# A change to a kernel

A Trainium2 kernel in raw Bass. Each change is traced through the code before it is run; then its result is given, and at the end why.

## The inputs

From the reference program:

~~~python
kernel_name = 'mk_gnn_preln_d4_gnn_r32_41ba97'
~~~

The reference program's inputs, by name, type and shape:

~~~text
x: float32 [3125, 128]
src: int32 [103125]
dst: int32 [103125]
edge_attr_64: float32 [103125, 64]
edge_type_100: int32 [103125]
L0_gnn_msg_w1: float32 [192, 128]
L0_gnn_msg_b1: float32 [128]
L0_gnn_msg_w2: float32 [128, 128]
L0_gnn_msg_b2: float32 [128]
L0_gnn_upd_w1: float32 [256, 128]
L0_gnn_upd_b1: float32 [128]
L0_gnn_upd_w2: float32 [128, 128]
L0_gnn_upd_b2: float32 [128]
L1_gnn_W: float32 [128, 128]
L1_gnn_attn: float32 [256]
L1_gnn_rel_emb: float32 [100, 1]
L2_gnn_W: float32 [128, 128]
L2_gnn_b: float32 [128]
L3_gnn_W_self: float32 [128, 128]
L3_gnn_b_self: float32 [128]
L3_gnn_W_neigh: float32 [128, 128]
L3_gnn_b_neigh: float32 [128]
~~~

## The kernel

This version passes the check below. Parts that the changes do not touch are left out, as marked.

~~~python
from contextlib import ExitStack
import concourse.bass as bass
from concourse import mybir
F32 = mybir.dt.float32
F16 = mybir.dt.float16
BF16 = mybir.dt.bfloat16
I32 = mybir.dt.int32
ALU = mybir.AluOpType
ACT = mybir.ActivationFunctionType
AX = mybir.AxisListType
ds = bass.ds
P = 128
D = 128
N = 3125
NT = -(-N // P)
# ... lines 16 to 38 left out
BANK = 512
# ... lines 40 to 48 left out
    def __init__(self, eng, sem, count=None):
        self.eng, self.sem, self.value = eng, sem, [0] if count is None else count
# ... lines 51 to 54 left out
def build(nc, x, src, dst, ea, et, w1, b1, w2, b2, u1, c1, u2, c2,
# ... lines 56 to 60 left out
    with ExitStack() as top:
        def tsb(name, shape, dt=F32):
            return top.enter_context(nc.sbuf_tensor(name, shape, dt))
        def sem(name):
            return top.enter_context(nc.semaphore(name))
        X = tsb("X", [P, NT, D])
        H = tsb("H", [P, NT, D])
        HT = tsb("HT", [P, NP])
        ident = tsb("ident", [P, P])
# ... lines 70 to 75 left out
        ones = tsb("ones", [P, P])
# ... lines 77 to 80 left out
        S = tsb("S", [P, NT + 1, D + 1])
# ... lines 82 to 92 left out
        def msb(name, shape, dt=F32):
            return mid.enter_context(nc.sbuf_tensor(name, shape, dt))
# ... lines 95 to 101 left out
        with ExitStack() as srt:
            def sb(name, shape, dt=F32):
                return srt.enter_context(nc.sbuf_tensor(name, shape, dt))
# ... lines 105 to 121 left out
            with ExitStack() as ctx:
# ... lines 123 to 126 left out
                def fb(name, shape, dt=F32):
                    return ctx.enter_context(nc.sbuf_tensor(name, shape, dt))
# ... lines 129 to 163 left out
                s_ld = sem("p_weights")
                s_pd = sem("p_padding")
                s_z = sem("p_zero_row")
# ... lines 167 to 170 left out
                s_mm = sem("p_counted")
# ... lines 172 to 183 left out
                def _(sp):
                    sp.wait_ge(s_pd, 4)
                    for k, a in enumerate((dst, src, et)):
                        av = a[0:(P - 1) * EC].rearrange("(p c) -> p c", c=EC)
                        sp.dma_start(raw[0:PW, k, :], av[0:PW, :]).then_inc(s_ix, 16)
                        sp.dma_start(raw[PW:P - 1, k, :], av[PW:P - 1, :]).then_inc(s_ix, 16)
                        sp.dma_start(raw[P - 1:P, k, 0:ER], a[(P - 1) * EC:E].rearrange("(p c) -> p c", p=1)).then_inc(s_ix, 16)
                    sp.wait_ge(s_z, 2)
                    with sp.Fori(0, CLEARED) as n:
                        sp.dma_start(zv[ds(n, 1)].squeeze(0), zrow[:].rearrange("p k w -> p (k w)")).then_inc(s_zd, 16)
                @block.scalar
                def _(act):
                    act.wait_ge(s_pd, 4)
                    act.dma_start(X[:, 0:NT - 1, :], x[0:(NT - 1) * P, :].rearrange("(t p) d -> p t d", p=P)).then_inc(s_xl, 16)
                    act.dma_start(X[0:NR, NT - 1, :], x[(NT - 1) * P:N, :]).then_inc(s_xl, 16)
                    for to, fr in ((wl["w1a"], w1[0:P, :]), (wl["w2"], w2), (wl["u1a"], u1[0:P, :]),
# ... lines 200 to 202 left out
                        act.dma_start(to if to.shape[0] == ED else to[:], fr).then_inc(s_ld, 16)
                    for name, fr in (("b1", b1), ("bs", bs), ("bn", bn)):
                        act.dma_start(brow[name][:], fr.rearrange("(a d) -> a d", a=1)).then_inc(s_ld, 16)
                    act.dma_start(c1col[:], c1.rearrange("(d a) -> d a", a=1)).then_inc(s_ld, 16)
                    act.dma_start(b2col[:], b2.rearrange("(d a) -> d a", a=1)).then_inc(s_ld, 16)
                    act.dma_start(c2bc[:], c2.partition_broadcast(P)).then_inc(s_ld, 16)
                    with nc.allow_non_contiguous_dma(reason="the attention vector as two columns"):
                        act.dma_start(at[:], attn.rearrange("(a d) -> d a", a=2)).then_inc(s_ld, 16)
                    act.dma_start(relt[:], rel.rearrange("r a -> a r").partition_broadcast(P).rearrange("p a r -> p (a r)")).then_inc(s_ld, 16)
                    act.wait_ge(s_ln["stats"], 1)
                    nc.scalar.activation(rstd[:], mv[:, :, 1], ACT.Sqrt, bias=eps[:, 0:1]).then_inc(s_ln["root"], 1)
                    act.wait_ge(s_ln["stats"], 2)
                    for t in range(NT):
                        nc.scalar.activation(H[:, t, :], X[:, t, :], ACT.Relu, bias=nbias[:, t:t + 1],
                                             scale=rstd[:, t:t + 1]).then_inc(s_ln["h"], 1)
                    act.wait_ge(s_con, 4)
                    for n in range(NS):
                        a, b = n * 5, min(n * 5 + 5, NCH)
                        hv = hist[:, n % 2, 0:20 * NT].rearrange("p (h x) -> p h x", x=4 * NT)
                        act.wait_ge(s_mm, n + 1)
                        nc.scalar.activation(runs[:, a:b, 0:3 * NT], hv[:, 0:b - a, 0:3 * NT], ACT.Copy)
                        nc.scalar.activation(runs[0:QP, a:b, 3 * NT:4 * NT], hv[0:QP, 0:b - a, 3 * NT:4 * NT],
                                             ACT.Copy).then_inc(s_hc, 1)
# ... lines 226 to 234 left out
                def _(pool):
# ... lines 236 to 238 left out
                    nc.gpsimd.memset(zrow[:], 0.0).then_inc(s_z, 1)
                    pool.wait_ge(s_z, 1)
                    nc.gpsimd.memset(zrow[:, :, D:D + 2], -1.0).then_inc(s_z, 1)
                    line(iota25[:], [[1, NT]])
                    line(iota32[:], [[1, QP]])
                    nc.gpsimd.memset(ident[:], 0.0).then_inc(s_pc, 1)
# ... lines 245 to 261 left out
                    nc.gpsimd.tensor_copy(identh[:], ident[:]).then_inc(s_con, 1)
                @block.vector
                def _(dve):
                    link = Chain(dve, s_ch)
                    lnk = Chain(dve, s_ln["chain"])
                    def onehots(n):
                        if n >= 2:
                            dve.wait_ge(s_mm, n - 1)
# ... lines 270 to 276 left out
                    nc.vector.memset(X[:, NT - 1, :], 0.0).then_inc(s_pd, 1)
# ... lines 278 to 301 left out
                    nc.vector.scalar_tensor_tensor(nbias[:], mv[:, :, 0], -1.0, rstd[:],
                                                   ALU.mult, ALU.mult).then_inc(s_ln["stats"], 1)
# ... lines 304 to 355 left out
                    dve.wait_ge(s_ld, 16 * 19)
# ... lines 357 to 364 left out
                    dve.wait_ge(s_ld, 16 * 19)
# ... lines 366 to 393 left out
                def _(pe):
# ... lines 395 to 404 left out
                    for n in range(NS):
# ... lines 406 to 413 left out
                        last.then_inc(s_mm, 1)
# ... lines 415 to 422 left out
                    pe.wait_ge(s_ld, 16 * 19)
                    for k in range(2):
                        nc.tensor.transpose(wt[:, k, :], wraw[k][:], ident[:]).then_inc(s_w, 1)
# ... lines 426 to 429 left out
                    nc.tensor.transpose(hist[:, 0, P:2 * P], wl["W1"][:], ident[:]).then_inc(s_w, 1)
# ... lines 431 to 448 left out
            with ExitStack() as ctx:
                def sb2(name, shape, dt=F32):
                    return ctx.enter_context(nc.sbuf_tensor(name, shape, dt))
                def pb2(name, shape, dt=F32):
                    return ctx.enter_context(nc.psum_tensor(name, shape, dt))
# ... lines 454 to 521 left out
                def load_last(eng, i, b, h, n):
                    c0 = (P - 1) * EC + (i * 2 + h) * CH
                    eng.dma_start(ef[P - 1:P, b, h, 0:n, :], ea[ds(c0, n), :].unsqueeze(0)).then_inc(s_row[b][h], 16)
                @block.sync
                def _(sp):
                    with sp.Fori(CLEARED, TT // ZR) as n:
                        sp.dma_start(zv[ds(n, 1)].squeeze(0), zrow[:].rearrange("p k w -> p (k w)")).then_inc(s_zd, 16)
                    whole = ER // CH // 2
                    even = whole // 2 * 2
                    with sp.Fori(1, even // 2) as m:
                        for b in range(2):
                            for h in range(2):
                                sp.wait_ge(s_te, (m * 2 + b - 2) * PAIRS + (MEET + 1, PAIRS)[h])
                                load(sp, m * 2 + b, b, h)
                                load_last(sp, m * 2 + b, b, h, CH)
                    for i in range(even, BODIES):
                        for h in range(2):
                            sp.wait_ge(s_te, (i - 2) * PAIRS + (MEET + 1, PAIRS)[h])
                            load(sp, i, i % 2, h)
                            n = min(CH, ER - (i * 2 + h) * CH)
                            if n > 0:
                                load_last(sp, i, i % 2, h, n)
                            else:
                                load_last(sp, 0, i % 2, h, 1)
                @block.scalar
                def _(act):
# ... lines 548 to 556 left out
                    def turned(i, h, first):
# ... lines 558 to 562 left out
                        nc.scalar.activation(ohT[0:QP, h, 3, :], tq[0:QP, 3, :], ACT.Copy).then_inc(s_ot, 1)
                    def projected(i, q):
                        act.wait_ge(s_q, i * PAIRS + q + 1)
                        nc.scalar.activation(rowv[:, 2 * q:2 * q + 2, 0:D], pe_q[:, q % 2, 0:2 * D].rearrange("p (c d) -> p c d", d=D),
                                             ACT.Copy).then_inc(s_cq, 1)
                    def indices(i, h, first):
# ... lines 569 to 574 left out
                        nc.scalar.activation(rows[:, h, :, D + 2:D + 3].squeeze(2), relc[:, h, :], ACT.Copy).then_inc(s_idx, 1)
                    def step(i, first, final):
                        for q in range(PAIRS):
                            act.wait_ge(s_te, i * PAIRS + q + 1)
                            nc.scalar.activation(eT[:, q % 2, :], pe_t[:, q % 2, 0:P], ACT.Copy).then_inc(s_ce, 1)
# ... lines 580 to 597 left out
                def _(dve):
# ... lines 599 to 633 left out
                    def places(i, h):
# ... lines 635 to 644 left out
                        nc.vector.tensor_tensor(junkL[:], lk[:, 0:CH * NT].rearrange("p (c d) -> p c d", d=NT), ohD[:, h, :, :],
                                                ALU.mult).then_inc(s_lc, 1)
                        dve.wait_ge(s_lc, 3 * n + 1)
                        nc.vector.tensor_reduce(look[:, h, :], junkL[:], AX.X, ALU.add).then_inc(s_lc, 1)
# ... lines 649 to 675 left out
                def _(pe):
# ... lines 677 to 750 left out
                def _(pool):
                    nc.gpsimd.memset(ef[:], 0.0).then_inc(s_pad, 1)
                    nc.gpsimd.memset(rows[:], 0.0).then_inc(s_pad, 1)
                    pool.wait_ge(s_zd, 16 * (TT // ZR))
                    def step(i):
                        for k in range(K):
                            h, c = k // CH, k % CH
                            if c == 0:
                                pool.wait_ge(s_idx, i * 2 + h + 1)
                                pool.wait_ge(s_pos, i * 2 + h + 1)
                            if c in (0, 4, 8):
                                pool.wait_ge(s_cq, i * PAIRS + NEED[h][c // 4])
                                pool.sem_inc(s_go, 1)
                            pool.indirect_dma_start(
                                sortd, bass.IndirectOffsetOnAxis(ap=posi[:, h, c:c + 1], axis=0),
                                rows[:, h, c, :], None).then_inc(s_sc[h], 16)
                    step(0)
                    with pool.Fori(1, BODIES) as i:
                        step(i)
                    for h in range(2):
                        pool.wait_ge(s_sc[h], 16 * CH * BODIES)
        with ExitStack() as ctx:
            def sb(name, shape, dt=F32):
                return ctx.enter_context(nc.sbuf_tensor(name, shape, dt))
            def pb(name, shape, dt=F32):
                return ctx.enter_context(nc.psum_tensor(name, shape, dt))
# ... lines 777 to 832 left out
            def _(sp):
                def step(i, k):
                    n = i * RING + k
                    rows = loads(nc, mybir.EngineType.SP, tilei[0:1, 2, ds(n * G, G)], DUMMY + SUMS * G - 1)
                    for j in range(G):
                        sp.wait_ge(s_acc, n * G + j + 1)
                        sp.dma_start(ar[:, ds(rows[j], P, NT), :].rearrange("a p c -> p a c"),
                                     acc[:, k % SUMS, j, :].rearrange("p (a c) -> p a c", a=2)).then_inc(s_w[k % SUMS], 16)
                for r in range(RING // 2):
                    load(sp, r, r)
                with sp.Fori(0, LOOPS) as i:
                    for k in range(RING):
                        step(i, k)
                for p in range(SUMS):
                    sp.wait_ge(s_w[p], 16 * G * (LOOPS * RING // SUMS))
            @block.gpsimd
            def _(pool):
# ... lines 850 to 883 left out
            def _(act):
                def negative(i, k, first):
# ... lines 886 to 889 left out
                    nc.scalar.activation(excess[:, k % 2, :, :], pre[:, k % 2, :, :], ACT.Relu, scale=-0.8).then_inc(s_y, 1)
                def fields(i, r, first):
# ... lines 892 to 894 left out
                    nc.scalar.activation(low16[:, 2 * r:2 * r + 2, :], rt[:, 2 * r:2 * r + 2, :, D], ACT.Copy).then_inc(s_lf, 1)
                def step(i, k, first, final):
# ... lines 897 to 900 left out
                    nc.scalar.activation(dT[:, k % 2, :, :], pdt[:, k % 2, 0:G, :], ACT.Copy).then_inc(s_cd, 1)
# ... lines 902 to 923 left out
            def _(pe):
# ... lines 925 to 989 left out
            def _(dve):
# ... lines 991 to 1009 left out
                def collect(i, k, first, j):
# ... lines 1011 to 1019 left out
                    nc.vector.scalar_tensor_tensor(acc[:, k % SUMS, j, :], before,
                                                   keep[:, at:at + 1] if isinstance(at, int) else keep[:, ds(at, 1)],
                                                   pm[:, j // 2, j % 2, :], ALU.mult, ALU.add).then_inc(s_acc, 1)
# ... lines 1023 to 1078 left out
        HALF = [(0, 12), (12, NT)]
        assert HALF[0][1] * P % BANK == 0
        with ExitStack() as lay:
            ss = lay.enter_context(nc.sbuf_tensor("ss", [P, 5, NT], F32))
# ... lines 1083 to 1091 left out
            with ExitStack() as ctx:
                def sb(name, shape, dt=F32):
                    return ctx.enter_context(nc.sbuf_tensor(name, shape, dt))
                def pb(name, shape, dt=F32):
                    return ctx.enter_context(nc.psum_tensor(name, shape, dt))
# ... lines 1097 to 1133 left out
                def _(sp):
                    for r in range(R):
                        sp.dma_start(ab[:, r, :, :], arv[0, r, :, :, :]).then_inc(s_ab[r], 16)
                @block.gpsimd
                def _(pool):
                    pool.wait_ge(s_od, 2)
                    for c in range(NC):
                        t = tiles(c)
                        k = len(t)
                        nc.gpsimd.tensor_tensor(ODt[:, t[0]:t[0] + k, :], OD[:].unsqueeze(1).to_broadcast([NT, k, P]),
                                                ident[0:NT, t[0]:t[0] + k].unsqueeze(2).to_broadcast([NT, k, P]),
                                                ALU.mult).then_inc(s_or, 1)
                    nc.gpsimd.memset(MX[:], 0.0)
                @block.tensor
                def _(pe):
# ... lines 1149 to 1185 left out
                    nc.tensor.transpose(hp[0:NT, 0:P], S[:, 0:NT, D:D + 1].squeeze(2), ident[:]).then_inc(s_od, 1)
# ... lines 1187 to 1202 left out
                    nc.tensor.transpose(hp[0:1, 0:P], m1[:], ident[:]).then_inc(s_pe, 1)
                    pe.wait_ge(s_dv, 2)
                    nc.tensor.matmul(hp[:, P:P + 1], ones[0:1, :], m2[:], start=True, stop=True).then_inc(s_pe, 1)
                @block.scalar
                def _(act):
                    nc.scalar.activation(c02[:], c1col[:], ACT.Copy, scale=0.2).then_inc(s_c, 1)
                    act.wait_ge(s_c, 1)
                    def copy(c):
# ... lines 1211 to 1214 left out
                        nc.scalar.activation(ST[:, c % 2, 0:b - a], tp[:, c % 2, 0:b - a], ACT.Copy).then_inc(s_tc, 1)
                    def part(c):
# ... lines 1217 to 1220 left out
                        nc.scalar.activation(Y2[:, c % 2, 0:b - a], mm[:, c % 2, 0:b - a], ACT.Identity, scale=0.2,
                                             bias=c02[:, 0:1]).then_inc(s_y, 1)
                    def root(c):
# ... lines 1224 to 1226 left out
                        nc.scalar.activation(rstd[:, t[0]:t[0] + len(t)], mv[:, t[0]:t[0] + len(t), 1], ACT.Sqrt,
                                             bias=eps[:, 0:1]).then_inc(s_sq, 1)
                    def normal(c):
                        act.wait_ge(s_nb, c + 1)
                        for t in tiles(c):
                            last = nc.scalar.activation(H[:, t, :], X[:, t, :], ACT.Relu, bias=nbias[:, t:t + 1],
                                                        scale=rstd[:, t:t + 1])
# ... lines 1234 to 1247 left out
                def _(dve):
# ... lines 1249 to 1269 left out
                    def scale(c):
# ... lines 1271 to 1275 left out
                        nc.vector.scalar_tensor_tensor(nbias[:, a:b], mv[:, a:b, 0], -1.0, rstd[:, a:b],
                                                       ALU.mult, ALU.mult).then_inc(s_nb, 1)
# ... lines 1278 to 1295 left out
                    link(nc.vector.tensor_copy(ss[:, 0, :], pss[:, 0:NT, 0]))
                    nc.vector.tensor_scalar(ss[:, 1, :], ss[:, 0, :], 0.01, None, ALU.mult)
                    nc.vector.tensor_scalar(ss[:, 3, :], ss[:, 0, :], 0.99, None, ALU.mult)
                    nc.vector.tensor_scalar(ss[:, 4, :], ss[:, 0, :], -0.01, None, ALU.mult)
                    nc.vector.tensor_reduce(m1[:], ss[:, 0, :], AX.X, ALU.min).then_inc(s_dv, 1)
                    dve.wait_ge(s_pe, 2)
                    nc.vector.tensor_reduce(m2[:], hp[0:1, 0:P], AX.X, ALU.min).then_inc(s_dv, 1)
                    dve.wait_ge(s_pe, 3)
                    link(nc.vector.tensor_scalar(mn[:, 0:1], hp[:, P:P + 1], -1.0, None, ALU.add))
                    nc.vector.tensor_scalar(ss[:, 2, :], ss[:, 0, :], mn[:, 0:1], None, ALU.subtract)
            with ExitStack() as ctx:
                un = ctx.enter_context(nc.sbuf_tensor("un", [P, NT, P], F32))
                MXv = MX[:].rearrange("p (q d) -> p q d", q=NT)
                BIG = 1e30
                s_ld = s_ab
# ... lines 1311 to 1315 left out
                def _(sp):
                    def load(s, r):
                        sp.dma_start(ab[:, r, :, :], arv[0, ds(s, 1), :, :, :].squeeze(0)).then_inc(s_ld[r], 16)
                    with sp.Fori(1, NT // R) as i:
                        for r in range(R):
                            sp.wait_ge(s_un, ((i - 1) * R + r) * 2 + 2)
                            load(i * R + r, r)
                @block.scalar
                def _(act):
                    def step(i, first):
                        for r in range(R):
                            s = i * R + r
                            act.wait_ge(s_ld[r], i * 16 + 16)
                            for h, (a, b) in enumerate(HALF):
                                if not (first and r == 0):
                                    act.wait_ge(s_mx, s * 2 + h - 1)
                                act.sem_inc(s_ago, 1)
                                nc.scalar.activation(un[:, a:b, :], ab[:, r, a:b, :], ACT.Relu, bias=ss[:, 2, ds(s, 1)],
                                                     scale=-BIG).then_inc(s_un, 1)
                    step(0, True)
                    with act.Fori(1, NT // R) as i:
                        step(i, False)
                @block.vector
                def _(dve):
                    def step(s, first):
                        for h, (a, b) in enumerate(HALF):
                            dve.wait_ge(s_un, s * 2 + h + 1)
                            if not first:
                                dve.wait_ge(s_mx, s * 2 + h - 1)
                            nc.vector.scalar_tensor_tensor(MXv[:, a:b, :], un[:, a:b, :], ss[:, 2, ds(s, 1)], MXv[:, a:b, :],
                                                           ALU.subtract, ALU.min).then_inc(s_mx, 1)
                    step(0, True)
                    with dve.Fori(1, NT) as s:
                        step(s, False)
            blocks.close()
            RB = lay.enter_context(nc.sbuf_tensor("RB", [P, 2, NP], F32))
            DN = lay.enter_context(nc.sbuf_tensor("DN", [P, 2, BANK], F32))
            with ExitStack() as ctx:
# ... lines 1354 to 1356 left out
                tp = ctx.enter_context(nc.psum_tensor("x_tp", [P, 2, BANK], F32))
                pr = ctx.enter_context(nc.psum_tensor("x_pr", [2 * NT, BANK], F32))
# ... lines 1359 to 1369 left out
                def _(pe):
                    for c, (a, b) in enumerate(CUTS):
                        if c >= 2:
                            pe.wait_ge(s_r, c - 1)
                        for t in range(a // P, b // P):
                            last = nc.tensor.transpose(tp[:, c % 2, t * P - a:(t + 1) * P - a], MX[:, t * P:(t + 1) * P], ident[:])
                        last.then_inc(s_t, 1)
                    pe.wait_ge(s_m, 1)
                    nc.tensor.transpose(pr[:, 0:P], dm[:], ident[:]).then_inc(s_mt, 1)
                @block.vector
                def _(dve):
                    link = Chain(dve, s_chain, chained)
                    for c, (a, b) in enumerate(CUTS):
                        dve.wait_ge(s_t, c + 1)
                        last = nc.vector.tensor_reduce(mc[:, 0, a // P:b // P],
                                                       tp[:, c % 2, 0:b - a].rearrange("p (t d) -> p t d", d=P), AX.X, ALU.min)
# ... lines 1386 to 1388 left out
                    link(nc.vector.scalar_tensor_tensor(mc[:, 1, :], mc[:, 0, :], -1.0, sd[:], ALU.mult, ALU.add))
                    link(nc.vector.scalar_tensor_tensor(mc[:, 2, :], mc[:, 1, :], 0.01, mc[:, 1, :], ALU.mult, ALU.max))
                    nc.vector.tensor_tensor(dm[:, 0:NT], sd[:], mc[:, 2, :], ALU.subtract)
                    nc.vector.scalar_tensor_tensor(dm[:, NT:2 * NT], sd[:], 0.01, mc[:, 2, :], ALU.mult,
# ... lines 1393 to 1402 left out
                def _(act):
                    act.wait_ge(s_rd, 1)
                    nc.scalar.activation(dinv[:, 1, :], dinv[:, 2, :], ACT.Sqrt).then_inc(s_a, 1)
                @block.sync
                def _(sp):
                    sp.dma_start(bbc[:], bb2.partition_broadcast(P)).then_inc(s_l, 16)
                    sp.wait_ge(s_l, 16)
                    sp.wait_ge(s_mc, 1)
                    sp.dma_start(nodes_row.rearrange("a (t p) -> (a t) p", p=P), dT[:]).then_inc(s_b, 16)
                    sp.wait_ge(s_b, 16)
                    sp.dma_start(RB[:].rearrange("p a n -> p (a n)"),
                                 nodes_row.rearrange("a n -> (a n)").partition_broadcast(P)).then_inc(s_b, 16)
                    sp.wait_ge(s_b, 32)
            with ExitStack() as ctx:
# ... lines 1417 to 1437 stand in the diff
                RBv = RB[:].rearrange("p a (q d) -> p a q d", q=NT)
                s_ld = [sem("w_load%d" % r) for r in range(LOADS)]
# ... lines 1440 to 1446 stand in the diff
                s_tr = sem("q_rows_turned")
                s_dc = sem("q_denominators")
                s_o = sem("q_out")
                s_x = sem("q_x")
                s_st = sem("n_moments")
                s_sq = sem("n_root")
# ... lines 1453 to 1459 left out
                def shared(c):
                    return num[:, NB if c % 2 == 0 else 2, :]
                def nodes2(t):
                    return H2[:, t, :] if t < HALF[0][1] else H[:, t, :]
                @block.sync
                def _(sp):
                    for k, (h, s) in enumerate(STEPS):
# ... lines 1467 to 1473 stand in the diff
                def _(act):
                    def exp(k):
                        h, s = STEPS[k]
# ... lines 1477 to 1491 stand in the diff
                    def root(h):
                        a, b = HALF[h]
                        act.wait_ge(s_st, h + 1)
                        nc.scalar.activation(rstd[:, a:b], mv[:, a:b, 1], ACT.Sqrt, bias=eps[:, 0:1]).then_inc(s_sq, 1)
                    def nodes(c):
                        act.wait_ge(s_nb, 1 if c in GROUPS[0] else 2)
                        for t in tiles(c):
                            last = nc.scalar.activation(nodes2(t), X[:, t, :], ACT.Relu, bias=nbias[:, t:t + 1],
                                                        scale=rstd[:, t:t + 1])
                        last.then_inc(s_h, 1)
                    def turned(c):
                        a, b = CUTS[c]
                        act.wait_ge(s_ht, c + 1)
                        nc.scalar.activation(HT[:, a:b], shared(c)[:, 0:b - a], ACT.Copy).then_inc(s_hc, 1)
                    for k in range(len(STEPS)):
# ... lines 1507 to 1517 left out
                    for c in GROUPS[1]:
                        nodes(c)
                @block.vector
                def _(dve):
                    link = Chain(dve, s_chain, chained)
                    def exponent(k):
# ... lines 1524 to 1530 stand in the diff
                        h, s = STEPS[k]
                        n, r = HALF[h][1] - HALF[h][0], ROWT[h]
                        dve.wait_ge(s_e, 3 * k + 2)
# ... lines 1534 to 1556 stand in the diff
                        nc.vector.reciprocal(rden[:, a:b], rden[:, a:b]).then_inc(s_dc, 1)
                        dve.wait_ge(s_dc, h + 1)
                    def update(c):
                        dve.wait_ge(s_o, c + 1)
                        for t in tiles(c):
                            last = nc.vector.scalar_tensor_tensor(X[:, t, :], shared(c)[:, t % 4 * P:(t % 4 + 1) * P], rden[:, t:t + 1],
                                                                  X[:, t, :], ALU.mult, ALU.add)
                        last.then_inc(s_x, 1)
                        dve.wait_ge(s_x, c + 1)
                        for t in tiles(c):
                            last = nc.vector.bn_stats(stats[:, t, :], X[:, t, :])
                        link(last)
                    def moments(h):
                        for t in range(*HALF[h]):
                            last = nc.vector.bn_aggr(mv[:, t, :], stats[:, t, :])
                        last.then_inc(s_st, 1)
                    def scales(h):
                        a, b = HALF[h]
                        dve.wait_ge(s_sq, h + 1)
# ... lines 1576 to 1589 stand in the diff
                            update(0)
                        if k == NT + 9:
                            update(1)
                        if k == NT + 11:
                            update(2)
# ... lines 1595 to 1601 stand in the diff
                    moments(1)
                    scales(1)
                    for c in GROUPS[1]:
# ... lines 1605 to 1644 stand in the diff
                        pe.wait_ge(s_dc, 1 if c in GROUPS[0] else 2)
                        pe.wait_ge(s_ev, c + (2 if c in GROUPS[0] else 3))
                        if c >= 2:
                            pe.wait_ge(s_x, c - 1)
                        for t in tiles(c):
                            last = nc.tensor.matmul(shared(c)[:, t % 4 * P:(t % 4 + 1) * P], DG[:, t * P:(t + 1) * P], wl["W1"][:],
                                                    start=True, stop=True)
                        last.then_inc(s_o, 1)
                    def turn_nodes(c):
                        pe.wait_ge(s_h, c + 1)
                        if c >= 2:
                            pe.wait_ge(s_hc, c - 1)
                        for t in tiles(c):
                            last = nc.tensor.transpose(shared(c)[:, t % 4 * P:(t % 4 + 1) * P], nodes2(t), ident[:])
# ... lines 1659 to 1670 stand in the diff
                        if k in (NT + 6, NT + 7):
                            out_products(k - NT - 6)
                        if k == NT + 9:
                            out_products(2)
                        if k in (NT + 17, NT + 18, NT + 19):
                            turn_nodes(k - NT - 17)
# ... lines 1677 to 1696 left out
        def gsb(name, shape, dt=F32):
            return gat.enter_context(nc.sbuf_tensor(name, shape, dt))
        ab = gsb("gab", [P, SLOTS, SG, BANK])
        hw = gsb("ghw", [P, NT, D])
        self_ = gsb("g_own", [P, NT, D])
        AG = gsb("g_sums", [P, 2, BANK])
# ... lines 1703 to 1709 left out
        def gather_chunk(pe, num, turn, c, between):
# ... lines 1711 to 1714 left out
            for s in range(NT):
# ... lines 1716 to 1720 left out
                last = nc.tensor.matmul(num[:, c % 2, 0:b - a], hw[:, s, :], ab[:, m % SLOTS, s % SG, 0:b - a],
# ... lines 1722 to 1726 left out
        def turn_sums(pe, tn, turn, c):
# ... lines 1728 to 1731 left out
            for t in tiles(c):
                o = t % 4 * P
                last = nc.tensor.transpose(tn[:, c % 2, o:o + P], AG[:, c % 2, o:o + P], ident[:])
            last.then_inc(s_gt, 1)
        def copy_sums(act, num, turn, c):
# ... lines 1737 to 1741 left out
            nc.scalar.activation(AG[:, c % 2, 0:b - a], num[:, c % 2, 0:b - a], ACT.Copy).then_inc(s_ga, 1)
# ... lines 1743 to 1750 left out
        with ExitStack() as ctx:
            def sb(name, shape, dt=F32):
                return ctx.enter_context(nc.sbuf_tensor(name, shape, dt))
            def pb(name, shape, dt=F32):
                return ctx.enter_context(nc.psum_tensor(name, shape, dt))
            Z = sb("c_z", [P, 2, BANK])
            Q = sb("c_q", [P, 2, BANK])
            V = sb("c_v", [P, 2, BANK])
            zp = pb("c_zp", [P, 2, BANK])
            num = pb("c_num", [P, 2, BANK])
            tn = pb("c_tn", [P, 2, BANK])
            hp = pb("c_hp", [P, 2, BANK])
            s_zm = sem("c_clamped")
            s_e = sem("c_exp")
# ... lines 1765 to 1770 left out
            def _(sp):
                for m in range(NC * NSG + SLOTS):
                    if m >= SLOTS:
                        sp.wait_ge(s_gpc, m - SLOTS + 1)
                    load_piece(sp, m)
            @block.tensor
            def _(pe):
                def nodes(c):
                    pe.wait_ge(s_nh, NC + c + 1)
                    if c >= 2:
                        pe.wait_ge(s_nc, NC + c - 1)
                    for t in tiles(c):
                        o = t % 4 * P
                        last = nc.tensor.transpose(hp[:, c % 2, o:o + P], H[:, t, :], ident[:])
                    last.then_inc(s_nt, 1)
                for c in range(NC):
                    weigh(pe, zp, 0, c, "W2")
                for c in range(NC):
                    between = {}
                    if c >= 1:
                        between[4] = lambda c=c: turn_sums(pe, tn, 0, c - 1)
                    if c >= 2:
                        between[14] = lambda c=c: nodes(c - 2)
                    gather_chunk(pe, num, 0, c, between)
                turn_sums(pe, tn, 0, NC - 1)
                nodes(NC - 2)
                nodes(NC - 1)
            @block.scalar
            def _(act):
                def stationary(c):
                    act.wait_ge(s_gz, c + 1)
                    for t in tiles(c):
                        last = nc.scalar.activation(hw[:, t, :], zp[:, c % 2, t % 4 * P:(t % 4 + 1) * P], ACT.Copy,
                                                    scale=dinv[:, 0, t:t + 1])
                    last.then_inc(s_gw, 1)
                def exp(c):
                    w = CUTS[c][1] - CUTS[c][0]
                    act.wait_ge(s_zm, c + 1)
                    nc.scalar.activation(Q[:, c % 2, 0:w], Q[:, c % 2, 0:w], ACT.Exp).then_inc(s_e, 1)
                def nodes(c):
                    t = tiles(c)
                    act.wait_ge(s_mv, 2 + c + 1)
                    nc.scalar.activation(rstd[:, t[0]:t[0] + len(t)], mv[:, t[0]:t[0] + len(t), 1], ACT.Sqrt,
                                         bias=eps[:, 0:1]).then_inc(s_sq, 1)
                    act.wait_ge(s_nb, 2 + c + 1)
                    for u in t:
                        last = nc.scalar.activation(H[:, u, :], X[:, u, :], ACT.Relu, bias=nbias[:, u:u + 1],
                                                    scale=rstd[:, u:u + 1])
# ... lines 1819 to 1826 left out
            def _(dve):
# ... lines 1828 to 1834 left out
                def mish(c):
# ... lines 1836 to 1847 left out
                    dve.wait_ge(s_e, c + 1)
# ... lines 1849 to 1864 left out
                    nc.vector.scalar_tensor_tensor(nbias[:, t0:t0 + k], mv[:, t0:t0 + k, 0], -1.0, rstd[:, t0:t0 + k],
                                                   ALU.mult, ALU.mult).then_inc(s_nb, 1)
# ... lines 1867 to 1877 left out
        with ExitStack() as ctx:
            def sb(name, shape, dt=F32):
                return ctx.enter_context(nc.sbuf_tensor(name, shape, dt))
            def pb(name, shape, dt=F32):
                return ctx.enter_context(nc.psum_tensor(name, shape, dt))
            Z = sb("Z3", [P, 2, BANK])
            zp = pb("f_zp", [P, 2, BANK])
            num = pb("f_num", [P, 2, BANK])
# ... lines 1886 to 1892 left out
            def _(sp):
                for m in range(NC * NSG + SLOTS, 2 * NC * NSG):
                    sp.wait_ge(s_gpc, m - SLOTS + 1)
                    load_piece(sp, m)
                for c in range(NC):
                    sp.wait_ge(s_gx, NC + c + 1)
                    a, b = CUTS[c]
                    if c < NC - 1:
                        sp.dma_start(out[a:b, :].rearrange("(t p) d -> p t d", p=P), X[:, a // P:b // P, :]).then_inc(s_out, 16)
                    else:
                        sp.dma_start(out[a:N, :], X[0:NR, NT - 1, :]).then_inc(s_out, 16)
                sp.wait_ge(s_out, 16 * NC)
            @block.tensor
            def _(pe):
                def self_terms(c):
                    if c >= 2:
                        pe.wait_ge(s_sc, c - 1)
                    for t in tiles(c):
                        o = t % 4 * P
                        nc.tensor.matmul(sf[:, c % 2, o:o + P], HT[:, t * P:(t + 1) * P], wl["WsT"][:], start=True, stop=False)
                        last = nc.tensor.matmul(sf[:, c % 2, o:o + P], ones[0:1, :], brow["bs"][:], start=False, stop=True)
                    last.then_inc(s_sf, 1)
                for c in range(NC):
                    weigh(pe, zp, 1, c, "WnT")
                for c in range(NC):
                    between = {}
                    if c >= 1:
                        between[4] = lambda c=c: turn_sums(pe, tn, 1, c - 1)
                    if c < NC - 1:
                        between[12] = lambda c=c: self_terms(c)
                    if c == NC - 2:
                        between[20] = lambda c=c: self_terms(NC - 1)
                    gather_chunk(pe, num, 1, c, between)
                turn_sums(pe, tn, 1, NC - 1)
            @block.scalar
            def _(act):
                for c in range(NC):
                    act.wait_ge(s_gz, NC + c + 1)
                    k = len(tiles(c))
                    nc.scalar.activation(hw[:, 4 * c:4 * c + k, :].rearrange("p t d -> p (t d)"), zp[:, c % 2, 0:k * P],
                                         ACT.Copy).then_inc(s_gw, 1)
                for c in range(NC):
                    copy_sums(act, num, 1, c)
            @block.vector
            def _(dve):
# ... lines 1938 to 1980 left out
~~~

## The check

Each version is built for the chip and then run in the instruction-level simulator with its race detector on. The run must end, and the outputs must be finite and agree with the reference within bounds. A version can fail by a data race, a semaphore race, a deadlock, NaN or inf, wrong values, a read of memory that it has not written, or a refusal by the build. The simulator fills memory that was never written with NaN and refuses most reads of bytes that still belong to an earlier tile.

## Change 1, to the kernel above

~~~diff
--- before.py
+++ after.py
@@ -1417,21 +1417,19 @@
                 def sb(name, shape, dt=F32):
                     return ctx.enter_context(nc.sbuf_tensor(name, shape, dt))
                 LOADS = 3
-                DT = 4
-                ROWT = [b - a - DT for a, b in HALF]
+                DV = 4
+                ROWT = [b - a - DV for a, b in HALF]
                 NB = len(CUTS)
-                DIAG = (NB, 0)
-                DROW = ((NB - 1, P), (1, 0))
-                RW = 3 * P
+                DROW = (NB, 0)
+                RW = BANK
                 STEPS = [(h, s) for h in range(2) for s in range(NT)]
                 GROUPS = [[c for c, (a, b) in enumerate(CUTS) if lo_ * P <= a < hi_ * P] for lo_, hi_ in HALF]
                 arb = sb("arb", [P, LOADS, 2, 13, P])
                 ex = sb("ex", [P, 3, 13, P])
                 rx = sb("rx", [P, 2, 13, P])
-                tmp2 = sb("tmp2", [P, 2, max(ROWT), P])
+                tmp2 = sb("tmp2", [P, 2, 13, P])
                 H2 = sb("H2", [P, HALF[0][1], D])
-                zb = sb("zb", [1, BANK])
-                dgm = sb("dgm", [P, DT, P])
+                zb = DN[0:1, 1, :]
                 dens = sb("dens", [P, NT])
                 rden = sb("rden", [P, NT])
                 num = ctx.enter_context(nc.psum_tensor("num", [P, NB + 1, BANK], F32))
@@ -1440,7 +1438,7 @@
                 s_t = sem("w_exponents")
                 s_e = sem("w_capped_exp_diagonal")
                 s_wt = sem("w_edge_and_relation_weights")
-                s_dg = sem("w_diagonal_products")
+                s_pm = sem("w_edge_weights_by_pool")
                 s_mm = sem("w_products")
                 s_z = sem("w_zero")
                 s_ev = sem("q_sums_copied")
@@ -1467,7 +1465,7 @@
                         a, b = HALF[h]
                         if k >= LOADS:
                             sp.wait_ge(s_wt, 2 * (k - LOADS) + 2)
-                            sp.wait_ge(s_dg, k - LOADS + 1)
+                            sp.wait_ge(s_pm, k - LOADS + 1)
                         sp.dma_start(arb[:, k % LOADS, :, 0:b - a, :].rearrange("p a q d -> p a (q d)"),
                                      arv[:, s, :, a:b, :].rearrange("a p q c -> p a (q c)")).then_inc(s_ld[k % LOADS], 16)
                 @block.scalar
@@ -1477,15 +1475,14 @@
                         n, r = HALF[h][1] - HALF[h][0], ROWT[h]
                         e = ex[:, k % 3, :, :]
                         act.wait_ge(s_t, k + 1)
-                        nc.scalar.activation(e[:, r:n, :], e[:, r:n, :], ACT.Relu, bias=ss[:, 4, s:s + 1],
+                        nc.scalar.activation(e[:, 0:r, :], e[:, 0:r, :], ACT.Relu, bias=ss[:, 4, s:s + 1],
                                              scale=-1.0).then_inc(s_e, 1)
-                        nc.scalar.activation(e[:, 0:r, :], e[:, 0:r, :], ACT.Exp, bias=ss[:, 1, s:s + 1]).then_inc(s_e, 1)
+                        nc.scalar.activation(e[:, r:n, :], e[:, r:n, :], ACT.Exp, bias=ss[:, 1, s:s + 1]).then_inc(s_e, 1)
                         act.wait_ge(s_e, 3 * k + 2)
-                        nc.scalar.activation(e[:, r:n, :], e[:, r:n, :], ACT.Exp, scale=-1.0).then_inc(s_e, 1)
+                        nc.scalar.activation(e[:, 0:r, :], e[:, 0:r, :], ACT.Exp, scale=-1.0).then_inc(s_e, 1)
                     def evacuate(h):
-                        bank, o = DROW[h]
                         act.wait_ge(s_mm, NT * (h + 1))
-                        nc.scalar.activation(DN[:, h, 0:RW], num[:, bank, o:o + RW], ACT.Copy).then_inc(s_ev, 1)
+                        nc.scalar.activation(DN[:, h, 0:RW], num[:, DROW[h], :], ACT.Copy).then_inc(s_ev, 1)
                         for c in GROUPS[h]:
                             a, b = CUTS[c]
                             nc.scalar.activation(DG[:, a:b], num[:, c, 0:b - a], ACT.Copy).then_inc(s_ev, 1)
@@ -1524,7 +1521,8 @@
                         h, s = STEPS[k]
                         a, b = HALF[h]
                         if k >= 3:
-                            dve.wait_ge(s_mm, k - 2)
+                            dve.wait_ge(s_pm, k - 2)
+                            dve.wait_ge(s_wt, 2 * k - 4)
                         nc.vector.scalar_tensor_tensor(ex[:, k % 3, 0:b - a, :], RBv[:, 0, a:b, :], ss[:, 3, s:s + 1],
                                                        RBv[:, 1, a:b, :], ALU.add, ALU.max).then_inc(s_t, 1)
                     def weights(k):
@@ -1534,23 +1532,17 @@
                         dve.wait_ge(s_ld[k % LOADS], 16 * (k // LOADS + 1))
                         if k >= 2:
                             dve.wait_ge(s_mm, k - 1)
-                        nc.vector.scalar_tensor_tensor(tmp2[:, k % 2, 0:r, :], ex[:, k % 3, 0:r, :], 2.0, arb[:, k % LOADS, 0, 0:r, :],
+                        nc.vector.scalar_tensor_tensor(tmp2[:, k % 2, r:n, :], ex[:, k % 3, r:n, :], 2.0, arb[:, k % LOADS, 0, r:n, :],
                                                        ALU.min, ALU.mult).then_inc(s_wt, 1)
                         dve.wait_ge(s_e, 3 * k + 3)
                         nc.vector.scalar_tensor_tensor(rx[:, k % 2, 0:n, :], ex[:, k % 3, 0:n, :], 2.0, arb[:, k % LOADS, 1, 0:n, :],
                                                        ALU.min, ALU.mult).then_inc(s_wt, 1)
-                    def diagonals(h):
-                        a, b = HALF[h]
-                        dve.wait_ge(s_mm, NT * (h + 1))
-                        link(nc.vector.tensor_tensor(dgm[:], num[:, DIAG[h], :].rearrange("p (q d) -> p q d", d=P),
-                                                     ident[:].unsqueeze(1).to_broadcast([P, DT, P]), ALU.mult))
-                        link(nc.vector.tensor_reduce(dens[:, b - DT:b], dgm[:], AX.X, ALU.add))
                     def denominators(h):
                         a, b = HALF[h]
                         dve.wait_ge(s_tr, h + 1)
-                        for g in range(-(-ROWT[h] // 3)):
-                            n = min(3, ROWT[h] - 3 * g)
-                            last = nc.vector.tensor_copy(dens[:, a + 3 * g:a + 3 * g + n],
+                        for g in range(-(-(b - a) // 4)):
+                            n = min(4, b - a - 4 * g)
+                            last = nc.vector.tensor_copy(dens[:, a + 4 * g:a + 4 * g + n],
                                                          num[:, 2, 0:n * P].rearrange("p (q d) -> p q d", d=P)[:, :, 32 * g])
                         link(last)
                         link(nc.vector.tensor_scalar(rden[:, a:b], dens[:, a:b], 1e-30, None, ALU.max))
@@ -1576,14 +1568,12 @@
                         link(nc.vector.reciprocal(rstd[:, a:b], rstd[:, a:b]))
                         nc.vector.scalar_tensor_tensor(nbias[:, a:b], mv[:, a:b, 0], -1.0, rstd[:, a:b],
                                                        ALU.mult, ALU.mult).then_inc(s_nb, 1)
-                    nc.vector.memset(zb[:], 0.0).then_inc(s_z, 1)
+                    nc.vector.memset(zb, 0.0).then_inc(s_z, 1)
                     exponent(0)
                     for k in range(len(STEPS)):
                         if k + 1 < len(STEPS):
                             exponent(k + 1)
                         weights(k)
-                        if k == NT + 3:
-                            diagonals(0)
                         if k == NT + 5:
                             denominators(0)
                         if k == NT + 8:
@@ -1595,7 +1585,6 @@
                             moments(0)
                         if k == NT + 14:
                             scales(0)
-                    diagonals(1)
                     denominators(1)
                     for c in GROUPS[1]:
                         update(c)
@@ -1605,40 +1594,46 @@
                         a, b = CUTS[c]
                         dve.wait_ge(s_ht, c + 1)
                         nc.vector.tensor_copy(HT[:, a:b], shared(c)[:, 0:b - a]).then_inc(s_hc, 1)
+                @block.gpsimd
+                def _(pool):
+                    def edge_weights(k):
+                        h, s = STEPS[k]
+                        r = ROWT[h]
+                        pool.wait_ge(s_e, 3 * k + 3)
+                        pool.wait_ge(s_ld[k % LOADS], 16 * (k // LOADS + 1))
+                        if k >= 2:
+                            pool.wait_ge(s_mm, k - 1)
+                        nc.gpsimd.tensor_tensor(tmp2[:, k % 2, 0:r, :], ex[:, k % 3, 0:r, :], arb[:, k % LOADS, 0, 0:r, :],
+                                                ALU.mult).then_inc(s_pm, 1)
+                    for k in range(len(STEPS)):
+                        edge_weights(k)
                 @block.tensor
                 def _(pe):
                     def clear(bank):
-                        nc.tensor.matmul(num[:, bank, :], ones[0:1, :], zb[:], start=True, stop=False, skip_group_check=True)
+                        nc.tensor.matmul(num[:, bank, :], ones[0:1, :], zb, start=True, stop=False, skip_group_check=True)
                     def products(k):
                         h, s = STEPS[k]
                         a, b = HALF[h]
-                        n, r = b - a, ROWT[h]
+                        n = b - a
                         final = s == NT - 1
-                        pe.wait_ge(s_e, 3 * k + 3)
-                        pe.wait_ge(s_ld[k % LOADS], 16 * (k // LOADS + 1))
-                        for j in range(DT):
-                            last = nc.tensor.matmul(num[:, DIAG[h], j * P:(j + 1) * P], ex[:, k % 3, r + j, :], arb[:, k % LOADS, 0, r + j, :],
-                                                    start=False, stop=final, skip_group_check=True)
-                        last.then_inc(s_dg, 1)
-                        bank, o = DROW[h]
-                        pe.wait_ge(s_wt, 2 * k + 1)
-                        flat = tmp2[:, k % 2, :, :].rearrange("p q d -> p (q d)")
-                        for g in range(-(-r // 3)):
-                            w = min(RW, r * P - g * RW)
-                            nc.tensor.matmul(num[32 * g:32 * g + 1, bank, o:o + w], ones[:, 0:1], flat[:, g * RW:g * RW + w],
-                                             start=False, stop=final, skip_group_check=True)
                         pe.wait_ge(s_wt, 2 * k + 2)
                         flat = rx[:, k % 2, :, :].rearrange("p q d -> p (q d)")
                         for c in GROUPS[h]:
                             ca, cb = CUTS[c]
-                            last = nc.tensor.matmul(num[:, c, 0:cb - ca], H[:, s, :], flat[:, ca - a * P:cb - a * P],
-                                                    start=(s == 0 and c < NB - 1), stop=final, skip_group_check=True)
+                            nc.tensor.matmul(num[:, c, 0:cb - ca], H[:, s, :], flat[:, ca - a * P:cb - a * P],
+                                             start=s == 0, stop=final, skip_group_check=True)
+                        pe.wait_ge(s_pm, k + 1)
+                        flat = tmp2[:, k % 2, :, :].rearrange("p q d -> p (q d)")
+                        for g in range(-(-n // 4)):
+                            w = min(RW, n * P - g * RW)
+                            last = nc.tensor.matmul(num[32 * g:32 * g + 1, DROW[h], 0:w], ones[:, 0:1], flat[:, g * RW:g * RW + w],
+                                                    start=False, stop=final, skip_group_check=True)
                         last.then_inc(s_mm, 1)
                     def turn_rows(h):
                         pe.wait_ge(s_ev, (1 + len(GROUPS[0]), 2 + len(GROUPS[0]))[h])
                         if h == 1:
                             pe.wait_ge(s_hc, len(GROUPS[0]))
-                        for j in range(3):
+                        for j in range(4):
                             last = nc.tensor.transpose(num[:, 2, j * P:(j + 1) * P], DN[:, h, j * P:(j + 1) * P], ident[:])
                         last.then_inc(s_tr, 1)
                     def out_products(c):
@@ -1659,12 +1654,10 @@
                         last.then_inc(s_ht, 1)
                     pe.wait_ge(s_z, 1)
                     clear(NB)
-                    clear(NB - 1)
                     for k in range(len(STEPS)):
                         if k == NT:
-                            pe.wait_ge(s_ev, 3)
+                            pe.wait_ge(s_ev, 2)
                             clear(0)
-                            clear(1)
                         products(k)
                         if k == NT + 4:
                             turn_rows(0)
~~~

### Trace

**Step 1. The hunks in order.**
- Constants: DT becomes DV = 4, and DIAG goes. DROW is (NB, 0) and RW = BANK. tmp2 grows to 13 tiles, dgm goes, and zb becomes `DN[0:1, 1, :]`.
- Semaphore s_dg is replaced by s_pm.
- SP: the arb slot reuse waits on s_pm instead of s_dg.
- ACT: the relu/exp cap moves to tiles 0:r and the plain exp to r:n. evacuate copies a whole bank.
- DVE: exponent waits on s_pm and s_wt. The first product covers r:n. diagonals is removed, and denominators uses groups of 4.
- Pool: a new block multiplies ex and arb into tmp2 0:r.
- PE: the diagonal matmuls are gone, the row matmuls come last in groups of 512, clear runs on banks 7 and 0 only, and the s_ev wait is 2.

**Step 2. Numbers.** NT = 25, so NP = 3200 and there are 7 cuts. NB = 7 and num has 8 banks. HALF is (0,12),(12,25), so ROWT = [8, 9]. GROUPS are 0..2 and 3..6, and DROW = (7, 0). Space per partition: tmp2 goes from 2·9·512 = 9216 to 2·13·512 = 13312, which is +4096. zb gives back 2048 and dgm 2048, so the net is 0.

**Step 3. ex, three slots.** The writer is exponent(k). Its readers are now ACT in place, DVE weights, and Pool; PE no longer reads ex. For k = 3 the waits are s_pm ≥ 1 (Pool step 0) and s_wt ≥ 2 (weights(0) complete). For k = 27: s_pm ≥ 25 and s_wt ≥ 50, which is weights(24). For k = 49: 47 and 94, which is step 46. Both readers had themselves waited for s_e ≥ 3k+3, so ACT is covered. All readers are ordered before the rewrite.

**Step 4. Does each reader see finished exponents?** ACT increments s_e with Relu on 0:r (3k+1), Exp on r:n (3k+2) and Exp on 0:r (3k+3). DVE's first product reads r:n after `dve.wait_ge(s_e, 3 * k + 2)`, which covers the Exp on r:n. The rx product waits for 3k+3. Pool waits for 3k+3 before reading 0:r. The second pass over 0:r waits 3k+2, past the Relu. The swap of ranges matches the thresholds.

**Step 5. Can Pool multiply an infinity by zero?** Pool's product has no min. On 0:r the value is exp(-relu(-(x + 0.01 s))), at most 1 and finite. On r:n, `2.0 ... ALU.min` caps the value before the multiply. Edge entries have an exponent at most 0 up to rounding, since the node maximum is subtracted, so a cap of 1 or 2 gives the same value there. The values stay right.

**Step 6. tmp2 and rx, two slots.** For k ≥ 2 both DVE and Pool wait s_mm ≥ k-1, i.e. products(k-2). s_mm is now on the last row matmul. The Trainium skill, on TensorE, says matmuls start and complete in program order, so the earlier rx matmuls are done too. DVE writes r:n and Pool 0:r, disjoint within a step. What of the changed r? At k = 24 (r = 8) DVE writes tile 8; at k = 26 (r = 9) Pool writes tile 8 in the same slot. Pool waits s_mm ≥ 25, and products(24) had waited s_wt ≥ 50, so the writes are ordered. PE reads rx and r:n after s_wt ≥ 2k+2, and 0:r after s_pm ≥ k+1.

**Step 7. arb, three slots.** The load of k waits for s_wt ≥ 2(k-3)+2 and s_pm ≥ k-2, both readers of k-3. Pool waits for the exact 16·(k//3+1), and no later load of that slot can be in flight by then. PE has no arb operand left, so losing its s_ld wait removes nothing needed.

**Step 8. Row products.** For n = 12: g = 0..2, w = 512. For n = 13: g = 0..3, with g = 3 having w = min(512, 1664-1536) = 128. The outputs are partitions 0, 32, 64 and now 96. Is 96 legal? The skill's TensorE page lists column starts 0/32/64/96, and M = 1 stays in that quadrant. The moving width of 512 fits one bank.

**Step 9. Zeroing and has_written.** `clear(NB)` with start=True writes zeros over 128 × 512 of bank 7, setting the bits, and the h = 0 rows accumulate. Bank 0 holds cut 0 until evacuation. At k = 25 PE waits s_ev ≥ 2: DN copy is 1, cut 0 is 2. Then it clears bank 0. ACT goes on to read banks 1 and 2 while PE writes 0 and 3..6, so no bank is shared. Bank 6 now holds only cut 6, so `start=s == 0` there clears no neighbour. Columns 128:512 of row 96 are zeros from the clear, hence written.

**Step 10. zb inside DN.** The memset of `DN[0:1, 1, :]` precedes s_z. Its readers are clear(7) at the start and clear(0) at k = 25. evacuate(0) writes only DN[:, 0]. evacuate(1) writes DN[:, 1] after s_mm ≥ 50, later than both clears. The operand is [1, 512] at partition 0 beside `ones[0:1, :]`, so K = 1 matches.

**Step 11. Turning and denominators.** turn_rows(0) waits s_ev ≥ 4, so bank 2 has been copied before four transposes fill its 512 columns. turn_rows(1) waits s_ev ≥ 5, the DN copy for h = 1, and s_hc ≥ 3 for bank 2. Column j·128+32g then holds the denominator of tile a+4g+j. h = 0: dens 0..11. h = 1: 12..15, 16..19, 20..23, 24. Every tile is covered without diagonals. The copies write disjoint ranges, and `link(last)` stands before the read; earlier copies precede it in a FIFO engine.

**Step 12. shared banks 7 and 2.** out_products(0) writes bank 7 after s_ev ≥ 2, past the DN copy of bank 7. Bank 2 is held by s_dc ≥ 1 until DVE has read it. The h = 1 rows accumulate in bank 0, which shared() never touches.

**Step 13. Deadlock.** Pool(k) needs exp(k), load(k) and products(k-2). products(k) needs Pool(k) and weights(k). exponent(k) needs Pool(k-3) and weights(k-3), both earlier. At k = 25 PE needs evacuate(0), which needs products(24) and so Pool(24) and exp(24). ACT's placement of evacuate is in left-out lines. exponent(28) formerly required products(25), so evacuate(0) had to come no later than exp(27). exponent(27) needs only Pool(24) and weights(24) with the DVE steps before it, and weights(25) waits s_mm ≥ 24. No cycle. denominators(0) at k = 30 needs turn_rows after products(29), and weights(30) before it needs only products(28). PE's wait for s_dc comes after products(31), whose weights follow denominators in DVE order without needing that PE step.

**Step 14. Legality on Pool.** `nc.gpsimd.tensor_tensor` has three fp32 SBUF operands with equal shapes [128, r, 128] and no PSUM. Pool reads nothing it wrote, so the hazard of one of its cores reading stale bytes that another wrote does not arise here.

**Step 15. Weighing.** No fault was found. The riskiest new access is the reuse of DN's second row as the zero row, closed by `act.wait_ge(s_mm, NT * (h + 1))` before evacuate(1). Next is the output at partition 96, supported by the listed column starts. The forecast is a pass.

Verdict before the run: it passes the check (chance of passing: 88 in 100).

### Result

The version passed the check. It also gave the right result on a Trainium2 chip.

## Why change 1 passed

A near version failed with a data race:

~~~text
RaceCondition: Single-core race (core 0)
WRITE(ex) without proper synchronization with prior op READ(ex) which is DVE instruction #6212, but this WRITE is only synchronized with DVE instructions through #6210.
Prior Instruction I-9203 : DVE TensorScalarPtr wait:S[w_capped_exp_diagonal]>=3 out=[dt.float32@rx_set:[[3328, 128], [1, 1536]]] in=[dt.float32@ex_set:[[4992, 128], [1, 1536]], 2, dt.float32@arb_set+1664:[[9984, 128], [1, 1536]]] op0=AluOpType.min reverse0=False op1=AluOpType.mult reverse1=False apply_transpose=False is_tensor_scalar_addr=False is_scalar_tensor_tensor=True is_tensor_tensor_scan=False negate_second_output=False  update:S[w_edge_and_relation_weights]++1
[cut]
~~~

From that version to this one:

~~~diff
--- before.py
+++ after.py
@@ -1523,4 +1523,5 @@
                         if k >= 3:
                             dve.wait_ge(s_pm, k - 2)
+                            dve.wait_ge(s_wt, 2 * k - 4)
                         nc.vector.scalar_tensor_tensor(ex[:, k % 3, 0:b - a, :], RBv[:, 0, a:b, :], ss[:, 3, s:s + 1],
                                                        RBv[:, 1, a:b, :], ALU.add, ALU.max).then_inc(s_t, 1)
~~~

The place most easily broken is reuse of the three `ex` slots. The code decides this case: before `exponent(k)` overwrites slot k % 3, every reader from step k-3 must be known complete.

The old `dve.wait_ge(s_mm, k - 2)` implied that, because `products(k-3)` had itself waited for both DVE products. The change drops that wait. `dve.wait_ge(s_pm, k - 2)` proves only that Pool step k-3 finished, which says nothing about DVE's second product. `dve.wait_ge(s_wt, 2 * k - 4)` supplies the missing part, since 2(k-3)+2 = 2k-4 is the count after both products of `weights(k-3)`.

The near version lacks only that line. Its message names DVE #6212, reading `ex` with `wait:S[w_capped_exp_diagonal]>=3`. That is the `rx` product of `weights(0)`, covering 12 tiles (1536 columns). The unordered write is likely `exponent(3)`, into the same slot 0. Its DVE knowledge ends at #6210, likely `exponent(1)`, learned through ACT.

DVE program order did not count as the missing order in the message. The Trainium skill's VectorE page measures stale same-engine reads after writes; it gives no measurement of this read-then-overwrite case. The passing version also ran correctly on the chip; the near version on a chip is not run.

The trace in hindsight. The forecast was right. Step 3 decided it: 1 and 2 for k = 3, 25 and 50 for k = 27, 47 and 94 for k = 49 all recount correctly, and each covers Pool and DVE of step k-3. Step 15 ranked the zero row in DN as riskiest, while the near version broke at `ex`.

The result settles the doubts about partition 96, the zero row and the absence of a cycle for this version. Step 13 inferred the position of `evacuate` from the old waits, as those lines are left out. Step 5 took the bound on edge exponents from code that is not fully printed. Step 2's seven cuts rest on the unprinted `CUTS`.

To carry over. When part of a product moves to another engine and the buffer-reuse wait moves with it, list every remaining reader of the old slot, those on the writer's own engine included, and check that some wait proves each one complete.
